# Transformer layer: latent attention, quantised feed-forward with low-rank adapters, layer normalisation

A Trainium2 kernel in raw Bass for eight cores, and a series of changes to it. Each change is traced through the code, then its result is given.

Five engine programs, `sp`, `pool`, `pe`, `act` and `dve`, run side by side and are ordered only by hand-written semaphore waits; SBUF tensors sit at fixed offsets and reuse bytes over time. `pe` first projects queries, keys and values, then walks score units per head pair while `act` takes exponentials, and the output projection with the first normalisation follows in 32 steps, with `moments`, `deviation`, `centred` and `normal` per block of 512 tokens. Feed-forward weights are loaded in 64 pieces, rounded to integers with `MAGIC`, and kept as bf16 in `RTF` and `RTP`. The feed-forward part runs over eight tiles of 256 tokens: `up`, a Gelu into `HH`, `down` and `adapter`, with column sums for the second normalisation built in `BK[6]` and `BK[7]`. `dve` turns those sums into mean and variance, and `sp` stores the finished blocks.

## The inputs

The reference program's inputs, by name, type and shape, before any split over the cores:

~~~text
L0_attn_x: float32 [8, 2048, 1024]
L0_attn_W_DQ: float32 [1024, 256]
L0_attn_W_UQ: float32 [256, 1024]
L0_attn_W_QR: float32 [256, 512]
L0_attn_W_DKV: float32 [1024, 256]
L0_attn_W_UK: float32 [256, 1024]
L0_attn_W_UV: float32 [256, 1024]
L0_attn_W_KR: float32 [1024, 32]
L0_attn_W_O: float32 [1024, 1024]
L0_ffn_W_fc: float32 [4096, 1024]
L0_ffn_b_fc: float32 [4096]
L0_ffn_A_fc: float32 [16, 1024]
L0_ffn_B_fc: float32 [4096, 16]
L0_ffn_W_proj: float32 [1024, 4096]
L0_ffn_b_proj: float32 [1024]
L0_ffn_A_proj: float32 [16, 4096]
L0_ffn_B_proj: float32 [1024, 16]
~~~

## The kernel

This version passes the check below. Parts that the changes do not touch are left out, as marked.

~~~python
import itertools
import math
import numpy as np
import concourse.bass as bass
import concourse.mybir as mybir
from concourse.bass_utils import run_bass_kernel_spmd
F32 = mybir.dt.float32
F16 = mybir.dt.float16
BF16 = mybir.dt.bfloat16
I8 = mybir.dt.int8
AF = mybir.ActivationFunctionType
ALU = mybir.AluOpType
AXX = mybir.AxisListType.X
S = 2048
D = 1024
H = 16
DH = 64
DHR = 32
DL = 256
DQK = DH + DHR
FF = 4096
RL = 16
MAGIC = 12582912.0
ISQ = 1.0 / math.sqrt(float(DQK))
TC = 256
NTC = S // TC
HI = math.exp(80.0 * ISQ)
LO = math.exp(-80.0 * ISQ)
NPAIR = 8
def pair_units():
    units = []
    for qb in range(4):
        for kt in range(4 * qb + 1):
            units.append((qb, [kt]))
        units += [(qb, [4 * qb + 3, 4 * qb + 1]), (qb, [4 * qb + 2])]
    return units
TILES = pair_units()
NU = len(TILES)
NG = NU * NPAIR
QB_END = [sum(1 for qb, _ in TILES if qb <= b) for b in range(4)]
LAG = 5
NPT = 8
NK = 64
def parts(u):
    qb, kts = TILES[u]
    out, o = [], 0
    for kt in kts:
        qlo = max(512 * qb, 128 * kt)
        out.append((kt, qlo, 512 * qb + 512 - qlo, o))
        o += out[-1][2]
    return out
def width(u):
    return sum(n for _, _, n, _ in parts(u))
def diagonal(u):
    qb, kts = TILES[u]
    return 128 * sum(kt >= 4 * qb for kt in kts)
CLIPS = list(itertools.accumulate(
    (diagonal(g % NU) > 0) + (width(g % NU) > diagonal(g % NU)) for g in range(NG)))
SCALE_AT = NG - 26
def block_end(n):
    return NU * (n // 4) + QB_END[n % 4] - 1
LN_AT = {block_end(n) + LAG: n for n in range(4 * NPAIR)}
EXP_AT = {g + 1: n for g, n in LN_AT.items()}
NORM_AT = {g + 2: n for g, n in LN_AT.items()}
NEXT_AT = (5, 12, 18, 29)
def score_items():
    items = []
    for c in range(NPAIR):
        for u in range(NU):
            items.append(("unit", NU * c + u, 0))
            if u in NEXT_AT and c + 1 < NPAIR:
                items.append(("next", c + 1, NEXT_AT.index(u)))
            if NU * c + u == SCALE_AT + 8:
                items.append(("scale", 0, 0))
    return items
ITEMS = score_items()
def build():
    nc = bass.Bass("TRN2", target_bir_lowering=False)
    def din(name, shape):
        return nc.dram_tensor(name, list(shape), F32, kind="ExternalInput")
# ... lines 81 to 100 left out
    out = nc.dram_tensor("out", [D, S], F32, kind="ExternalOutput")
    base = (nc.sbuf_base + 63) // 64 * 64
    def at(name, shape, dtype, off):
        size = shape[1] * mybir.dt.size(dtype)
        assert off % 32 == 0 and base + off + size <= nc.sbuf_top, name
        return nc.alloc_sbuf_tensor_at(name, list(shape), dtype, offset=base + off)
    XA = at("XA", [128, 8 * S], BF16, 0)
    def xa(i, tok, n):
        c = 4096 * (tok // 512) + 512 * i + tok % 512
        return XA[:, c:c + n]
    WQR = at("WQR", [128, 4 * H * DHR], BF16, 139776)
    WUV = at("WUV", [128, 2 * D], BF16, 143872)
    WDQ = at("WDQ", [128, 8 * DL], BF16, 147968)
    WDKV = at("WDKV", [128, 8 * DL], BF16, 152064)
    WKR = at("WKR", [128, 16 * DHR], BF16, 156160)
    RC = at("RC", [128, S], BF16, 157184)
    RDm = at("RDm", [128, S], BF16, 161280)
    RT = [at("RT%d" % i, [128, 512], BF16, 165376 + 1024 * i) for i in range(2)]
    CQ = at("CQ", [128, 2 * S], BF16, 32768)
    CKV = at("CKV", [128, 2 * S], BF16, 40960)
    QRt = at("QRt", [128, 4 * S], BF16, 49152)
    WUQ = at("WUQ", [128, 2 * D], BF16, 65536)
    WUK = at("WUK", [128, 2 * D], BF16, 69632)
    KRt = at("KRt", [32, S], BF16, 193024)
    QK = [at("QK%d" % b, [128, 4 * S], BF16, 73728 + 16384 * b) for b in range(2)]
    QH = [[QK[b][:, 2048 * i:2048 * i + 2048] for i in range(2)] for b in range(2)]
    KH = [[QK[b][:, 4096 + 2048 * i:6144 + 2048 * i] for i in range(2)] for b in range(2)]
    VP = at("VP", [128, 16 * D], BF16, 106496)
    PTB = [at("PT%d" % i, [128, 1024], BF16, 139264 + 2048 * i) for i in range(NPT)]
    RD = [at("RD%d" % i, [128, 512], F32, 155648 + 2048 * i) for i in range(2)]
    STG = at("STG", [128, 4096], F32, 176640)
    WOB = at("WOB", [128, 8 * D], BF16, 193024)
    TRI = at("TRI", [128, 512], BF16, 209408)
    ONES = at("ONES", [128, 64], BF16, 176128)
    QX = [at("QX%d" % i, [128, 1024], F32, 163840 + 4096 * i) for i in range(3)]
    XR = [at("XR%d" % i, [128, 4096], F32, 32768 + 16384 * i) for i in range(3)]
    AFT = at("AFT", [128, 1024], BF16, 81920)
    APT = at("APT", [128, 1024], BF16, 83968)
    BSF = at("BSF", [128, 1024], BF16, 86016)
    BSP = at("BSP", [128, 1024], BF16, 88064)
    RTF = at("RTF", [128, 32 * D], BF16, 90112)
    RTP = [at("RTP%d" % i, [128, 4096], BF16, o) for i, o in
           enumerate([163840, 49152, 57344, 65536, 73728, 32768, 40960, 155648])]
    YB = [at("YB%d" % i, [128, 512], BF16, 155648 + 1024 * i) for i in range(2)]
    YQ = [at("YQ%d" % i, [128, 512], BF16, 157696 + 1024 * i) for i in range(2)]
    RSC = [at("RSC%d" % i, [128, 512], F32, 159744 + 2048 * i) for i in range(2)]
    UPt = at("UPt", [128, TC], BF16, 172032)
    PTMP = [at("PTMP%d" % i, [128, TC], F32, 172544 + 1024 * i) for i in range(2)]
    TSQ = [at("TSQ%d" % i, [128, TC], BF16, 174592 + 512 * i) for i in range(2)]
    UO = at("UO", [128, 512], BF16, 175616)
    UZ = [at("UZ%d" % r, [128, 512], BF16, 185856 + 1024 * r) for r in range(4)]
    HH = at("HH", [128, 32 * TC], BF16, 193024)
    OST = [at("OST%d" % i, [128, TC], F32, 176640 + 1024 * i) for i in range(4)]
    OSX = [at("OSX%d" % i, [128, TC], F32, 193024 + 1024 * i) for i in range(8)]
    MB2 = at("MB2", [128, TC], F32, 180736)
    RS2 = at("RS2", [128, TC], F32, 181760)
    MXW = at("MXW", [128, 64], F32, 210432)
    MXT = at("MXT", [1, 256], F32, 159744)
    MX1 = at("MX1", [1, 64], F32, 211328)
    MXR = at("MXR", [128, 2], F32, 211584)
    SML = at("SML", [128, 16], F32, 211616)
    ONERF = at("ONERF", [1, 128], F32, 211680)
    ONEM = at("ONEM", [128, 128], BF16, 212192)
    BFCS = at("BFCS", [128, 32], F32, 212448)
    BPRS = at("BPRS", [128, 8], F32, 212576)
    MAGC = at("MAGC", [128, 1], F32, 212608)
    BIG = nc.alloc_psum_tensor("BIG", [128, 1024], F32)
    PSD = [nc.alloc_psum_tensor("PSD%d" % i, [128, 1024], F32) for i in range(2)]
    PSB = [PSD[0][:, 0:512], PSD[0][:, 512:1024], PSD[1][:, 0:512], PSD[1][:, 512:1024]] + \
        [nc.alloc_psum_tensor("PS%d" % i, [128, 512], F32) for i in (4, 5)]
    BK = [PSB[0], PSB[1], PSB[2], PSB[3], PSB[4], PSB[5], BIG[:, 0:512], BIG[:, 512:1024]]
    OB = [PSB[4], BIG[:, 0:512]]
    DB = [PSB[5], BIG[:, 512:1024]]
    UPB = [BK[0], BK[2], BK[3], BK[1], BK[4]]
    DNB = [BK[4], BK[5], BK[1]]
# ... lines 176 to 216 left out
    s_st1 = sem("s_st1")
    s_l1 = sem("s_l1")
    s_l1c = sem("s_l1c")
    s_l1n = sem("s_l1n")
# ... lines 221 to 226 left out
    s_uo = sem("s_uo")
    s_uz = sem("s_uz")
    s_fc = sem("s_fc")
    s_gelu = sem("s_gelu")
    s_upm = sem("s_upm")
    s_upt = sem("s_upt")
    s_pr = sem("s_pr")
    s_pa = sem("s_pa")
    s_y2 = sem("s_y2")
    s_sq2 = sem("s_sq2")
    s_stm = sem("s_stm")
    s_l2 = sem("s_l2")
    s_ln = sem("s_ln")
    s_rs = sem("s_rs")
    s_o1 = sem("s_o1")
    s_o2 = sem("s_o2")
    d_out = [sem("d_out%d" % i) for i in range(4)]
    groups = []
    for stage, nb in (("A", 0), ("A", 1), ("B", 0), ("A", 2), ("B", 1), ("A", 3), ("B", 2), ("B", 3)):
        if stage == "A":
            groups += [("kv", nb, 0), ("kv", nb, 1), ("q", nb, 0), ("q", nb, 1), ("kr", nb, 0)]
            continue
        for g in range(4):
            groups += [("qr", nb, g), ("qs", nb, g), ("v", nb, 2 * g), ("v", nb, 2 * g + 1)]
        groups += [("pq", nb, 0), ("pk", nb, 0)]
    ON_ACT = ("kv", "q", "v")
    ON_DVE = ("kr", "qr", "qs")
    acts = list(itertools.accumulate(1 if g[0] in ON_ACT else 0 for g in groups))
    dves = list(itertools.accumulate(1 if g[0] in ON_DVE else 0 for g in groups))
    def evicted(e, j):
        kind, nb, _ = groups[j]
        if kind in ON_ACT:
            e.wait_ge(s_eva, acts[j])
        elif kind in ON_DVE:
            e.wait_ge(s_evd, dves[j])
        elif kind == "pq":
            e.wait_ge(s_qcp, nb + 1)
        else:
            e.wait_ge(s_kcp, nb + 1)
    def piece(k):
        if k < 32:
            return wFCr[128 * k:128 * k + 128, :], RTF[:, 1024 * k:1024 * k + 1024], 0
        r = (k - 32) % 4
        return (wPRr[128 * (k - 32):128 * (k - 32) + 128, :],
                RTP[(k - 32) // 4][:, 1024 * r:1024 * r + 1024], 3)
    BUF = [k % 7 for k in range(32)] + [7, 8, 9, 10, 0, 1, 2, 3, 11, 12, 13, 14] + \
        [k % 4 for k in range(44, NK)]
    USE = [BUF[:k + 1].count(BUF[k]) for k in range(NK)]
    ON_SCALAR = range(7, 38)
    def slot_of(k):
        b = BUF[k]
        if b < 4:
            return STG[:, 1024 * b:1024 * b + 1024]
        if b < 7:
            return QX[b - 4][:, :]
        return XR[1 + (b - 7) // 4][:, 1024 * ((b - 7) % 4):1024 * ((b - 7) % 4) + 1024]
    def landed(e, k):
        e.wait_ge(d_qw[BUF[k]], 16 * USE[k])
    def quant_upto(dc):
        return min(NK, 56 + 3 * dc)
    def normal_of(s):
        md = {3: [0], 4: [1], 5: [2], 6: [3], 7: [4, 5], 0: [6, 7]}.get(s % 8, [])
        return (s - 9) // 8, md if s >= 11 else []
    def qk_of(b, i, nb):
        return QK[b][64 * i:64 * i + 64, :].rearrange("p (k h t) -> p k h t", k=2, h=2)[
            :, :, i, 512 * nb:512 * nb + 512]
    def released(e, j):
        kind, a, nb = ITEMS[j]
        if kind == "unit":
            e.wait_ge(s_exp, a + 1)
        elif kind == "next":
            e.wait_ge(s_qcp, 4 * a + nb + 1)
            e.wait_ge(s_kcp, 4 * a + nb + 1)
        else:
            e.wait_ge(s_sml, 1)
    def heads2(t, a, b):
        return t[:, 0:1024].rearrange("p (h x) -> p h x", h=2)[:, :, a:b]
    def y2(t, dc):
        return xa(dc, TC * t, TC)
    def sp(e):
        e.dma_start(BFCS[:, :], bFC[:, :]).then_inc(d_bias, 16)
# ... lines 308 to 312 left out
        def rotary(c):
            e.wait_ge(s_qro, 13 + c // 2)
            for i, lo in ((0, 64), (1, 32)):
                h = 2 * c + i
                e.dma_start(QK[c % 2][lo:lo + 32, 2048 * i:2048 * i + 2048],
                            QRt[32 * (h % 4):32 * (h % 4) + 32,
                                2048 * (h // 4):2048 * (h // 4) + 2048]).then_inc(d_qr[c % 2], 16)
# ... lines 320 to 327 left out
        for k in range(NK):
            if USE[k] > 1:
                e.wait_ge(s_q2, k - BUF[:k][::-1].index(BUF[k]))
            if BUF[k] in (7, 11):
                e.wait_ge(s_xt, 16 if BUF[k] == 7 else 24)
            e.dma_start(slot_of(k), piece(k)[0]).then_inc(d_qw[BUF[k]], 16)
        for n in range(8 * NTC):
            t, dc = n // 8, n % 8
            e.wait_ge(s_o2, n + 1)
            src = OSX[dc] if t == NTC - 1 else OST[n % 4]
            e.dma_start(out[128 * dc:128 * dc + 128, TC * t:TC * t + TC],
                        src[:, 0:TC]).then_inc(d_out[n % 4], 16)
        for i in range(4):
            e.wait_ge(d_out[i], 16 * 2 * NTC)
    def pool(e):
        def load(dst, src, done):
            e.dma_start(dst, src).then_inc(done, 16)
        load(WDKV[:, :], wDKV[:, :], d_w["dkv"])
        for i in range(4):
# ... lines 347 to 381 left out
        for dst, src in ((AFT, aFCp), (APT, aPRp), (BSF, bFCp), (BSP, bPRp)):
            e.wait_ge(s_qk, NG - 6)
            e.dma_start(dst[:, :], src[:, :]).then_inc(d_ad, 16)
        e.wait_ge(s_xt, 8)
        for o in range(0, 4096, 1024):
            e.dma_start(XR[0][:, o:o + 1024], xP[:, 12288 + o:13312 + o]).then_inc(d_x2[3], 16)
    def pe(e):
        for k, (kind, nb, m) in enumerate(groups):
# ... lines 390 to 407 left out
            else:
# ... lines 409 to 428 left out
                for l, (lhs, rhs) in enumerate(pairs):
                    mm = e.matmul(bank[:, 0:512], lhs, rhs, start=(l == 0), stop=(l == 1))
            mm.then_inc(s_mm0, 1)
        def scores(g, slot):
            c, u = g // NU, g % NU
            for i, rows in ((0, 96), (1, 128)):
                for kt, qlo, ext, at in parts(u):
                    for hf in range(2):
                        mm = e.matmul(
                            PSD[slot][64 * hf:64 * hf + 64, 512 * i + at:512 * i + at + ext],
                            KH[c % 2][i][0:rows, 128 * kt + 64 * hf:128 * kt + 64 * hf + 64],
                            QH[c % 2][i][0:rows, qlo:qlo + ext], start=True, stop=True)
            mm.then_inc(s_qk, 1)
        def produce(c, nb, slot):
            for k, (w, x) in enumerate(((WUQ, CQ), (WUK, CKV))):
                for l in range(2):
                    for i in range(2):
                        o = D * l + 128 * c + 64 * i
                        mm = e.matmul(PSD[slot][64 * i:64 * i + 64, 512 * k:512 * k + 512],
                                      w[:, o:o + 64],
                                      x[:, 2048 * l + 512 * nb:2048 * l + 512 * nb + 512],
                                      start=(l == 0), stop=(l == 1))
            mm.then_inc(s_prd, 1)
        def attend(g):
            c, u = g // NU, g % NU
# ... lines 454 to 466 left out
            for kt, qlo, ext, at in parts(u):
                lq = qlo - 512 * qb
                for i in range(2):
                    mm = e.matmul(DB[n % 2][64 * i:64 * i + 64, lq:lq + ext], ONES[:, :],
                                  PTB[g % NPT][:, 512 * i + at:512 * i + at + ext],
                                  start=first, stop=last)
            mm.then_inc(s_pv, 1)
        e.wait_ge(s_zero, 4)
        e.wait_ge(s_ones, 1)
        e.wait_ge(s_eva, acts[-1])
        e.wait_ge(s_evd, dves[-1])
        for j, (kind, a, nb) in enumerate(ITEMS):
# ... lines 479 to 493 left out
            else:
                e.wait_ge(s_mx1, 16)
                e.matmul(PSD[j % 2][:, 0:6], ONERF[0:1, :], MX1[0:1, 32:38], start=True,
                         stop=True).then_inc(s_smm, 1)
        for g in range(NG - LAG, NG):
            attend(g)
        def sums(s):
# ... lines 501 to 507 left out
            e.wait_ge(s_yc, s + 1)
            e.matmul(BK[bank][:, 0:512], ONEM[:, :], YB[s % 2][:, :],
                     start=(ds == 0), stop=(ds == 7))
            e.wait_ge(s_sq1, s + 1)
            e.matmul(BK[bank + 1][:, 0:512], ONEM[:, :], YQ[s % 2][:, :],
                     start=(ds == 0), stop=(ds == 7)).then_inc(s_st1, 1)
        def adapt(nb):
            if nb == 0:
                e.wait_ge(d_ad, 16 * 4)
                e.wait_ge(s_l1, 6)
            e.wait_ge(s_xt, 8 * nb + 8)
            for i in range(8):
                mm = e.matmul(BK[5 if nb == 0 else 3][:, 0:512], AFT[:, 128 * i:128 * i + 128],
                              xa(i, 512 * nb, 512), start=(i == 0), stop=(i == 7))
            mm.then_inc(s_um, 1)
        e.wait_ge(d_wo, 16 * 8)
        for s in range(32):
# ... lines 525 to 527 left out
            if s >= 4:
                e.wait_ge(s_y, s - 3)
            else:
                e.wait_ge(s_exp, NG)
            for hc in range(8):
                mm = e.matmul(BK[s % 4][:, 0:512],
                              WOB[:, 1024 * ds + 128 * hc:1024 * ds + 128 * hc + 128],
                              xa(hc, 512 * nb, 512), start=(hc == 0), stop=(hc == 7))
            mm.then_inc(s_wom, 1)
            if s >= 2:
                sums(s - 2)
            if s == 28:
                adapt(0)
        sums(30)
        sums(31)
        def statistics(t, dc):
            n = 8 * t + dc
            if dc == 0:
                if t:
                    e.wait_ge(s_l2, 3 * t)
                else:
                    e.wait_ge(s_sub, 32)
            e.wait_ge(s_y2, n + 1)
            e.matmul(BK[6][:, 0:TC], ONEM[:, :], y2(t, dc),
                     start=(dc == 0), stop=(dc == 7))
            e.wait_ge(s_sq2, n + 1)
            e.matmul(BK[7][:, 0:TC], ONEM[:, :], TSQ[n % 2][:, 0:TC],
                     start=(dc == 0), stop=(dc == 7)).then_inc(s_stm, 1)
        def up(t, oc):
            k = 32 * t + oc
            if t == 0:
                e.wait_ge(s_q2, oc + 1)
            if oc == 0:
                e.wait_ge(s_uo, 5 + 4 * (t // 2) if t else 1)
                e.wait_ge(s_xt, 8 * (t // 2) + 8)
                if t:
                    e.wait_ge(s_upt, t)
                else:
                    e.wait_ge(s_y, 32)
            if t and oc in (3, 4):
                e.wait_ge(s_pa, 8 * t - 5 + oc)
            elif oc == 4:
                e.wait_ge(s_sub, 24)
            if oc >= 5:
                e.wait_ge(s_gelu, k - 4)
            for i in range(8):
                e.matmul(UPB[oc % 5][:, 0:TC], RTF[:, 1024 * oc + 128 * i:1024 * oc + 128 * i + 128],
                         xa(i, TC * t, TC), start=(i == 0), stop=False)
            q, r, o = oc // 4, oc % 4, TC * (t % 2)
            if t:
                lhs, rhs = BSF[:, 128 * q:128 * q + 128], UZ[r][:, o:o + TC]
            else:
                rows = slice(32 * r, 32 * r + 16)
                lhs, rhs = BSF[rows, 128 * q:128 * q + 128], UO[rows, o:o + TC]
            e.matmul(UPB[oc % 5][:, 0:TC], lhs, rhs, start=False, stop=True).then_inc(s_fc, 1)
        def down(t, dc):
            n = 8 * t + dc
            if t == 0:
                e.wait_ge(s_q2, 32 + 4 * dc + 4)
            if dc >= 3:
                e.wait_ge(s_pa, n - 2)
            elif dc < 2 and t:
                e.wait_ge(s_pa, n - 1)
            for f in range(32):
                if dc == 0 and f >= 30:
                    e.wait_ge(s_gelu, 32 * t + f + 1)
                e.matmul(DNB[dc % 3][:, 0:TC], RTP[dc][:, 128 * f:128 * f + 128],
                         HH[:, TC * f:TC * f + TC], start=(f == 0), stop=False)
        def adapter(t, dc):
            e.wait_ge(s_upt, t + 1)
            e.matmul(DNB[dc % 3][:, 0:TC], BSP[:, 128 * dc:128 * dc + 128], UPt[:, 0:TC],
                     start=False, stop=True).then_inc(s_pr, 1)
        for t in range(NTC):
            for oc in range(32):
                up(t, oc)
                if t and oc == 1:
                    statistics(t - 1, 7)
            e.wait_ge(s_gelu, 32 * t + 30)
            down(t, 0)
            e.wait_ge(s_gelu, 32 * t + 32)
            for f in range(32):
                j = f % 4
                mm = e.matmul(BK[0][32 * j:32 * j + 32, 0:TC], APT[:, 32 * f:32 * f + 32],
                              HH[:, TC * f:TC * f + TC], start=(f < 4), stop=(f >= 28))
            mm.then_inc(s_upm, 1)
            down(t, 1)
            adapter(t, 0)
            adapter(t, 1)
            for dc in range(2, 8):
                down(t, dc)
                if dc == 2:
                    statistics(t, 0)
                    if t in (1, 3, 5):
                        adapt((t + 1) // 2)
                statistics(t, dc - 1)
                adapter(t, dc)
        statistics(NTC - 1, 7)
    def act(e):
        def logarithm(n):
            e.wait_ge(s_pv, block_end(n) + 1)
            if n >= 2:
                e.wait_ge(s_nrm, n - 1)
            e.activation(RD[n % 2][:, :], DB[n % 2][:, 0:512], AF.Ln).then_inc(s_dln, 1)
        def reciprocal(n):
            e.wait_ge(s_dln, n + 1)
            e.activation(RD[n % 2][:, :], RD[n % 2][:, :], AF.Exp, scale=-1.0).then_inc(s_rd, 1)
        def deviation(nb):
            rsc = RSC[nb % 2]
            e.wait_ge(s_l1, 2 * nb + 2)
            e.activation(rsc[:, :], rsc[:, :], AF.Ln).then_inc(s_l1n, 1)
            e.wait_ge(s_l1n, nb + 1)
            e.activation(rsc[:, :], rsc[:, :], AF.Exp, scale=-0.5).then_inc(s_l1r, 1)
        for k, (kind, nb, m) in enumerate(groups):
            bank = BK[k % 8]
            if kind in ON_ACT or kind == "pq":
                e.wait_ge(s_mm0, k + 1)
            if kind in ("kv", "q"):
                dst = CKV if kind == "kv" else CQ
                e.copy(dst[:, 2048 * m + 512 * nb:2048 * m + 512 * nb + 512],
                       bank[:, 0:512]).then_inc(s_eva, 1)
            elif kind == "v":
                o = D * (4 * nb + m // 2) + 512 * (m % 2)
                e.copy(VP[:, o:o + 512], bank[:, 0:512]).then_inc(s_eva, 1)
            elif kind == "pq":
                e.copy(QH[0][0][0:64, 512 * nb:512 * nb + 512], bank[0:64, 0:512])
                e.copy(QH[0][1][64:128, 512 * nb:512 * nb + 512],
                       bank[64:128, 0:512]).then_inc(s_qcp, 1)
        for j, (kind, a, nb) in enumerate(ITEMS):
            if kind == "unit":
                ext = width(a % NU)
# ... lines 658 to 672 left out
        def round_piece(k):
            sl = slot_of(k)
            landed(e, k)
            e.activation(sl, sl, AF.Identity, bias=MAGC[:, 0:1],
                         scale=SML[:, 0:1] if k < 32 else SML[:, 3:4]).then_inc(s_q1, 1)
        e.wait_ge(s_sml, 1)
        for s in range(32):
# ... lines 680 to 688 left out
            e.copy(YB[s % 2][:, :], y).then_inc(s_yc, 1)
            e.activation(YQ[s % 2][:, :], y, AF.Square).then_inc(s_sq1, 1)
            if s >= 3:
                round_piece(s + 4)
# ... lines 693 to 695 left out
        def deviations(t):
            e.wait_ge(s_l2, 3 * t + 3)
            e.activation(RS2[:, :], RS2[:, :], AF.Ln).then_inc(s_ln, 1)
            e.wait_ge(s_ln, t + 1)
            e.activation(RS2[:, :], RS2[:, :], AF.Exp, scale=-0.5).then_inc(s_rs, 1)
        e.wait_ge(d_bias, 32)
        for t in range(NTC):
            for oc in range(32):
                k = 32 * t + oc
                e.wait_ge(s_fc, k + 1)
                if t:
                    e.wait_ge(s_pr, 8 * t)
                e.activation(HH[:, TC * oc:TC * oc + TC], UPB[oc % 5][:, 0:TC], AF.Gelu,
                             bias=BFCS[:, oc:oc + 1], scale=SML[:, 2:3]).then_inc(s_gelu, 1)
            if t:
                deviations(t - 1)
            for dc in range(8):
                n = 8 * t + dc
                e.wait_ge(s_pr, n + 1)
                if n >= 2:
                    e.wait_ge(s_y2, n - 1)
                e.activation(PTMP[n % 2][:, 0:TC], DNB[dc % 3][:, 0:TC],
                             AF.Identity, bias=BPRS[:, dc:dc + 1],
                             scale=SML[:, 5:6]).then_inc(s_pa, 1)
                e.wait_ge(s_y2, n + 1)
                if n >= 2:
                    e.wait_ge(s_stm, n - 1)
                e.activation(TSQ[n % 2][:, 0:TC], y2(t, dc),
                             AF.Square).then_inc(s_sq2, 1)
        deviations(NTC - 1)
    def dve(e):
        def round_piece(k):
            landed(e, k)
            e.tensor_scalar(slot_of(k), slot_of(k), SML[:, 0:1] if k < 32 else SML[:, 3:4], MAGIC,
                            ALU.mult, ALU.add).then_inc(s_q1v, 1)
        def integers(k):
            if k in ON_SCALAR:
                e.wait_ge(s_q1, k - 6)
            else:
                e.wait_ge(s_q1v, k + 1 if k < 7 else k - 30)
            e.tensor_scalar(piece(k)[1], slot_of(k), MAGIC, None,
                            ALU.subtract).then_inc(s_q2, 1)
        def quant_step(k):
            if k < NK:
                round_piece(k)
            integers(k - 1)
# ... lines 742 to 745 left out
        e.memset(MAGC[:, :], MAGIC)
        e.memset(ONEM[:, :], 1.0 / 1024.0)
        e.memset(ONERF[0:1, :], 1.0)
        e.wait_ge(d_w["rc"], 16)
# ... lines 750 to 755 left out
        keys = queries = 0
        for k, (kind, nb, m) in enumerate(groups):
            bank = BK[k % 8]
            tok = slice(512 * nb, 512 * nb + 512)
            if kind in ON_DVE or kind == "pk":
                e.wait_ge(s_mm0, k + 1)
            if kind == "kr":
# ... lines 763 to 766 left out
                keys += 1
                e.tensor_mul(RT[0][0:32, :], bank[0:32, 0:512], RC[0:32, tok])
                e.tensor_mul(RT[1][0:32, :], bank[32:64, 0:512], RDm[32:64, tok]).then_inc(s_evd, 1)
                e.wait_ge(s_evd, dves[k])
                e.tensor_add(KRt[0:32, tok], RT[0][0:32, :], RT[1][0:32, :]).then_inc(s_kro, 1)
            elif kind == "qr":
# ... lines 773 to 775 left out
                queries += 1
                e.tensor_mul(RT[0][:, :], bank[:, 0:512], RC[:, tok]).then_inc(s_evd, 1)
            elif kind == "qs":
                e.tensor_mul(RT[1][:, :], bank[:, 0:512], RDm[:, tok]).then_inc(s_evd, 1)
                e.wait_ge(s_evd, dves[k])
                e.tensor_add(QRt[:, 2048 * m:2048 * m + 2048][:, tok], RT[0][:, :],
                             RT[1][:, :]).then_inc(s_qro, 1)
            elif kind == "pk":
                e.tensor_copy(KH[0][0][0:64, tok], bank[0:64, 0:512])
                e.tensor_copy(KH[0][1][64:128, tok], bank[64:128, 0:512]).then_inc(s_kcp, 1)
        def absmax(ci):
            e.wait_ge(d_ax[ci % 4], 16 * (ci // 4 + 1))
            e.tensor_reduce(MXW[:, ci:ci + 1], STG[:, 1024 * (ci % 4):1024 * (ci % 4) + 1024],
                            AXX, ALU.max, apply_absolute_value=True).then_inc(s_ax, 1)
        def normalise(n):
            c, qb = n // 4, n % 4
            e.wait_ge(s_rd, n + 1)
            e.tensor_mul(xa(c, 512 * qb, 512), OB[n % 2][:, 0:512], RD[n % 2][:, :]).then_inc(s_nrm, 1)
        def scale(m):
# ... lines 795 to 809 left out
                         MX1[0:1, c + 2:c + 3]).then_inc(s_mx1, 1)
            e.wait_ge(s_mx1, n + 5)
            for j, (src, f) in enumerate(((c + 1, 127.0), (c + 1, 254.0), (c, 1.0 / 127.0))):
                e.tensor_scalar(MX1[0:1, 32 + 3 * m + j:33 + 3 * m + j], MX1[0:1, src:src + 1], f,
                                None, ALU.mult).then_inc(s_mx1, 1)
        def moments(nb):
            bank, rsc = 4 + 2 * (nb % 2), RSC[nb % 2]
            e.wait_ge(s_st1, 8 * nb + 8)
            if nb >= 2:
                e.wait_ge(s_xt, 8 * nb - 8)
            e.tensor_copy(rsc[:, :], BK[bank][:, 0:512]).then_inc(s_l1c, 1)
            e.wait_ge(s_l1c, nb + 1)
            e.tensor_mul(rsc[:, :], rsc[:, :], rsc[:, :]).then_inc(s_l1, 1)
            e.wait_ge(s_l1, 2 * nb + 1)
            e.scalar_tensor_tensor(rsc[:, :], BK[bank + 1][:, 0:512], 1e-5, rsc[:, :], ALU.add,
                                   ALU.subtract).then_inc(s_l1, 1)
        def centred(nb, md):
            y = XR[nb % 3][:, 512 * md:512 * md + 512]
            if md == 0:
                e.wait_ge(s_l1r, nb + 1)
            e.tensor_sub(y, y, BK[4 + 2 * (nb % 2)][:, 0:512]).then_inc(s_sub, 1)
        def normal(nb, md):
            y = XR[nb % 3][:, 512 * md:512 * md + 512]
            e.wait_ge(s_sub, 8 * nb + md + 1)
            e.tensor_mul(xa(md, 512 * nb, 512), y, RSC[nb % 2][:, :]).then_inc(s_xt, 1)
        def factor(nb):
            e.wait_ge(s_um, nb + 1)
            if nb == 0:
                e.tensor_scalar(UO[:, :], BK[5][:, 0:512], SML[:, 1:2], None,
                                ALU.mult).then_inc(s_uo, 1)
            else:
                for r in range(4):
                    rows = slice(32 * r, 32 * r + 32)
                    e.tensor_scalar(UZ[r][rows, :], BK[3][rows, 0:512], SML[rows, 1:2], None,
                                    ALU.mult).then_inc(s_uo, 1)
        e.wait_ge(d_w["tri"], 16)
        for j, (kind, g, _) in enumerate(ITEMS):
            if j + 1 < len(ITEMS):
                then, c, nb = ITEMS[j + 1]
# ... lines 849 to 884 left out
        for s in range(32):
# ... lines 886 to 889 left out
            e.wait_ge(s_wom, s + 1)
            e.tensor_add(y, BK[s % 4][:, 0:512], y).then_inc(s_y, 1)
            mb, mds = normal_of(s)
            for md in mds:
# ... lines 894 to 921 left out
        def centre(t, dc):
            n = 8 * t + dc
            if t < NTC - 1:
                if n >= 4:
                    e.wait_ge(d_out[n % 4], 16 * (n // 4))
                o = OST[n % 4]
            else:
                o = OSX[dc]
            e.tensor_sub(o[:, 0:TC], y2(t, dc), MB2[:, :]).then_inc(s_o1, 1)
        def divide(t, dc):
            n = 8 * t + dc
            if dc == 0:
                e.wait_ge(s_rs, t + 1)
            e.wait_ge(s_o1, n + 1)
            o = OST[n % 4] if t < NTC - 1 else OSX[dc]
            e.tensor_mul(o[:, 0:TC], o[:, 0:TC], RS2[:, :]).then_inc(s_o2, 1)
        kq = 45
        for t in range(NTC):
            if t == 0:
                while kq <= quant_upto(-1):
                    quant_step(kq)
                    kq += 1
            e.wait_ge(s_upm, t + 1)
            if t:
                e.wait_ge(s_pr, 8 * t)
            e.tensor_scalar(UPt[:, 0:TC], BK[0][:, 0:TC], SML[:, 4:5], None,
                            ALU.mult).then_inc(s_upt, 1)
            for dc in range(8):
                n = 8 * t + dc
                if t == 0:
                    while kq <= quant_upto(dc):
                        quant_step(kq)
                        kq += 1
                e.wait_ge(s_pa, n + 1)
                if t and dc == 0:
                    e.wait_ge(s_stm, 8 * t)
                e.tensor_add(y2(t, dc), PTMP[n % 2][:, 0:TC], y2(t, dc)).then_inc(s_y2, 1)
                if t:
                    centre(t - 1, dc)
                    if dc:
                        divide(t - 1, dc - 1)
                if dc == 3 and t in (1, 3, 5):
                    factor((t + 1) // 2)
                if dc == 5 and t == 0:
                    for r in range(4):
                        e.memset(UZ[r][:, :], 0.0).then_inc(s_uz, 1)
                    e.wait_ge(s_uz, 4)
                    for r in range(4):
                        rows = slice(32 * r, 32 * r + 32)
                        e.tensor_copy(UZ[r][rows, :], UO[rows, :]).then_inc(s_uo, 1)
            if t:
                divide(t - 1, 7)
                e.wait_ge(s_o2, 8 * t)
            e.wait_ge(s_stm, 8 * t + 8)
            e.tensor_copy(MB2[:, :], BK[6][:, 0:TC]).then_inc(s_l2, 1)
            e.wait_ge(s_l2, 3 * t + 1)
            e.tensor_mul(RS2[:, :], MB2[:, :], MB2[:, :]).then_inc(s_l2, 1)
            e.wait_ge(s_l2, 3 * t + 2)
            e.scalar_tensor_tensor(RS2[:, :], BK[7][:, 0:TC], 1e-5, RS2[:, :], ALU.add,
                                   ALU.subtract).then_inc(s_l2, 1)
        for dc in range(8):
            centre(NTC - 1, dc)
        for dc in range(8):
            divide(NTC - 1, dc)
    with nc.Block("main") as blk:
        blk.sync(sp)
# ... lines 988 to 990 left out
        blk.gpsimd(pool)
    return nc
_HOST_CACHE = {}
def _host_constants():
    if "c" in _HOST_CACHE:
        return _HOST_CACHE["c"]
    inv = 10000.0 ** (-np.arange(0, DHR, 2, dtype=np.float64) / DHR)
    ang = np.arange(S, dtype=np.float64)[:, None] * inv[None, :]
# ... lines 999 to 1007 left out
    tri = np.tile(tri, (1, 4))
    _HOST_CACHE["c"] = (C32, D32, tri)
    return _HOST_CACHE["c"]
def kernel(L0_attn_x, L0_attn_W_DQ, L0_attn_W_UQ, L0_attn_W_QR, L0_attn_W_DKV,
           L0_attn_W_UK, L0_attn_W_UV, L0_attn_W_KR, L0_attn_W_O,
# ... lines 1013 to 1017 left out
    def beside(a):
        a = f32(a)
        return f32(a.reshape(-1, 128, a.shape[1]).transpose(1, 0, 2).reshape(128, -1))
    wqr, wkr = f32(L0_attn_W_QR), f32(L0_attn_W_KR)
    swap = np.arange(H * DHR) ^ 1
# ... lines 1023 to 1063 left out
~~~

## The check

Each version is built for the chip and then run in the instruction-level simulator with its race detector on. The run must end, and the outputs must be finite and agree with the reference within bounds. A version can fail by a data race (a PSUM bank conflict among them), a semaphore race, a deadlock, NaN or inf, wrong values, a read of memory that it has not written, or a refusal by the build. The simulator fills memory that was never written with NaN and refuses most reads of bytes that still belong to an earlier tile.

## Change 1, to the kernel above

~~~diff
--- before.py
+++ after.py
@@ -819,7 +819,7 @@
                 e.wait_ge(s_xt, 8 * nb - 8)
             e.tensor_copy(rsc[:, :], BK[bank][:, 0:512]).then_inc(s_l1c, 1)
             e.wait_ge(s_l1c, nb + 1)
-            e.tensor_mul(rsc[:, :], rsc[:, :], rsc[:, :]).then_inc(s_l1, 1)
+            e.tensor_mul(rsc[:, :], BK[bank][:, 0:512], rsc[:, :]).then_inc(s_l1, 1)
             e.wait_ge(s_l1, 2 * nb + 1)
             e.scalar_tensor_tensor(rsc[:, :], BK[bank + 1][:, 0:512], 1e-5, rsc[:, :], ALU.add,
                                    ALU.subtract).then_inc(s_l1, 1)
~~~

In `moments`, the in-place square of `rsc` becomes a product of `BK[bank]`, read from PSUM, and the copy of it in `rsc`. Two things are to be checked: whether `BK[bank]` still holds the finished sums, with no other engine accessing that bank, when `tensor_mul` reads it, and whether the copy into `rsc` has landed by then under the `s_l1c` wait.

`moments` opens with `e.wait_ge(s_st1, 8 * nb + 8)`, and `sums` adds one to `s_st1` on the second of its two matmuls per step, so both chains of the block are complete. Later on the same queue `centred(nb, md)` reads `BK[4 + 2 * (nb % 2)]`, the same bank. At `md` 0 it waits for `s_l1r`, which `deviation` raises only after `s_l1` is 2·nb+2, one increment past this `tensor_mul`. The bank must therefore already stay whole from `tensor_copy` to `centred`, and the new read lies between them. For the last two blocks, `up` waits for `s_sub` 24 before `BK[4]` and `statistics` for 32 before `BK[6]`. The PSUM page of the Trainium skill allows one PSUM tensor input per vector instruction; the other, `rsc`, is in SBUF.

The copy raises `s_l1c` once per block when it completes, and `e.wait_ge(s_l1c, nb + 1)` precedes the product, so `rsc` has landed. Bank and copy hold the same fp32 values, so the square is unchanged. The `s_l1` count stays at two per block, so `deviation` starts as it did.

Verdict: it passes the check.

Result: the version passed the check.

## Change 2, to the kernel above

This one passes the check and is taken as given; later changes start from it.

~~~diff
--- before.py
+++ after.py
@@ -151,6 +151,10 @@
     UZ = [at("UZ%d" % r, [128, 512], BF16, 185856 + 1024 * r) for r in range(4)]
     HH = at("HH", [128, 32 * TC], BF16, 193024)
     OST = [at("OST%d" % i, [128, TC], F32, 176640 + 1024 * i) for i in range(4)]
+    TSF = [at("TSF%d" % i, [128, TC], F32, o) for i, o in enumerate([184832, 189952])]
+    SUM = [at("SUM%d" % i, [128, TC], F32, 182784 + 1024 * i) for i in range(2)]
+    HI2 = [at("HI2_%d" % i, [128, TC], BF16, 190976 + 512 * i) for i in range(2)]
+    LO2 = [at("LO2_%d" % i, [128, TC], BF16, 192000 + 512 * i) for i in range(2)]
     OSX = [at("OSX%d" % i, [128, TC], F32, 193024 + 1024 * i) for i in range(8)]
     MB2 = at("MB2", [128, TC], F32, 180736)
     RS2 = at("RS2", [128, TC], F32, 181760)
~~~

## Change 3, on top of change 2

~~~diff
--- before.py
+++ after.py
@@ -240,6 +240,9 @@
     s_sq2 = sem("s_sq2")
     s_stm = sem("s_stm")
     s_l2 = sem("s_l2")
+    s_acc = sem("s_acc")
+    s_hi = sem("s_hi")
+    s_lo = sem("s_lo")
     s_ln = sem("s_ln")
     s_rs = sem("s_rs")
     s_o1 = sem("s_o1")
@@ -294,6 +297,9 @@
     def qk_of(b, i, nb):
         return QK[b][64 * i:64 * i + 64, :].rearrange("p (k h t) -> p k h t", k=2, h=2)[
             :, :, i, 512 * nb:512 * nb + 512]
+    def by_blocks(t):
+        return t in (0, NTC - 1)
+    STM = [0] + list(itertools.accumulate(8 if by_blocks(t) else 1 for t in range(NTC)))
     def released(e, j):
         kind, a, nb = ITEMS[j]
         if kind == "unit":
@@ -557,6 +563,14 @@
             e.wait_ge(s_sq2, n + 1)
             e.matmul(BK[7][:, 0:TC], ONEM[:, :], TSQ[n % 2][:, 0:TC],
                      start=(dc == 0), stop=(dc == 7)).then_inc(s_stm, 1)
+        def totals(t):
+            e.wait_ge(s_l2, 3 * t)
+            for i in range(2):
+                e.wait_ge(s_hi, 2 * t - 1 + i)
+                e.matmul(BK[6 + i][:, 0:TC], ONEM[:, :], HI2[i][:, :], start=True, stop=False)
+                e.wait_ge(s_lo, 2 * t - 1 + i)
+                mm = e.matmul(BK[6 + i][:, 0:TC], ONEM[:, :], LO2[i][:, :], start=False, stop=True)
+            mm.then_inc(s_stm, 1)
         def up(t, oc):
             k = 32 * t + oc
             if t == 0:
@@ -604,8 +618,10 @@
         for t in range(NTC):
             for oc in range(32):
                 up(t, oc)
-                if t and oc == 1:
-                    statistics(t - 1, 7)
+                if t == 1 and oc == 1:
+                    statistics(0, 7)
+                if t > 1 and oc == 6:
+                    totals(t - 1)
             e.wait_ge(s_gelu, 32 * t + 30)
             down(t, 0)
             e.wait_ge(s_gelu, 32 * t + 32)
@@ -619,11 +635,12 @@
             adapter(t, 1)
             for dc in range(2, 8):
                 down(t, dc)
-                if dc == 2:
-                    statistics(t, 0)
-                    if t in (1, 3, 5):
-                        adapt((t + 1) // 2)
-                statistics(t, dc - 1)
+                if dc == 2 and t in (1, 3, 5):
+                    adapt((t + 1) // 2)
+                if by_blocks(t):
+                    if dc == 2:
+                        statistics(t, 0)
+                    statistics(t, dc - 1)
                 adapter(t, dc)
         statistics(NTC - 1, 7)
     def act(e):
@@ -939,6 +956,22 @@
             e.wait_ge(s_o1, n + 1)
             o = OST[n % 4] if t < NTC - 1 else OSX[dc]
             e.tensor_mul(o[:, 0:TC], o[:, 0:TC], RS2[:, :]).then_inc(s_o2, 1)
+        def gather(t, dc):
+            n = 8 * t + dc
+            for i, src in ((0, y2(t, dc)), (1, TSF[n % 2][:, 0:TC])):
+                e.wait_ge(s_sq2 if i else s_y2, n + 1)
+                if dc:
+                    e.wait_ge(s_acc, 2 * (n - 8) - 1 + i)
+                    e.tensor_add(SUM[i][:, :], SUM[i][:, :], src).then_inc(s_acc, 1)
+                else:
+                    e.tensor_copy(SUM[i][:, :], src).then_inc(s_acc, 1)
+        def split(t):
+            for i in range(2):
+                e.wait_ge(s_acc, 16 * t - 1 + i)
+                e.tensor_copy(HI2[i][:, :], SUM[i][:, :]).then_inc(s_hi, 1)
+            for i in range(2):
+                e.wait_ge(s_hi, 2 * t - 1 + i)
+                e.tensor_sub(LO2[i][:, :], SUM[i][:, :], HI2[i][:, :]).then_inc(s_lo, 1)
         kq = 45
         for t in range(NTC):
             if t == 0:
@@ -958,12 +991,14 @@
                         kq += 1
                 e.wait_ge(s_pa, n + 1)
                 if t and dc == 0:
-                    e.wait_ge(s_stm, 8 * t)
+                    e.wait_ge(s_stm, STM[t])
                 e.tensor_add(y2(t, dc), PTMP[n % 2][:, 0:TC], y2(t, dc)).then_inc(s_y2, 1)
                 if t:
                     centre(t - 1, dc)
                     if dc:
                         divide(t - 1, dc - 1)
+                if dc and not by_blocks(t):
+                    gather(t, dc - 1)
                 if dc == 3 and t in (1, 3, 5):
                     factor((t + 1) // 2)
                 if dc == 5 and t == 0:
@@ -973,10 +1008,13 @@
                     for r in range(4):
                         rows = slice(32 * r, 32 * r + 32)
                         e.tensor_copy(UZ[r][rows, :], UO[rows, :]).then_inc(s_uo, 1)
+            if not by_blocks(t):
+                gather(t, 7)
+                split(t)
             if t:
                 divide(t - 1, 7)
                 e.wait_ge(s_o2, 8 * t)
-            e.wait_ge(s_stm, 8 * t + 8)
+            e.wait_ge(s_stm, STM[t + 1])
             e.tensor_copy(MB2[:, :], BK[6][:, 0:TC]).then_inc(s_l2, 1)
             e.wait_ge(s_l2, 3 * t + 1)
             e.tensor_mul(RS2[:, :], MB2[:, :], MB2[:, :]).then_inc(s_l2, 1)
~~~

For the middle token tiles, `gather` and `split` on the vector engine and `totals` on the tensor engine replace the per-block `statistics` matmuls, while `act` is left as it was. Two things are to be checked: whether every `s_stm` value that `act` waits for is reached under the new counts, and whether `TSF` holds the squares when `gather` reads it.

On PE, `statistics(0, 0)` to `statistics(0, 7)` bring `s_stm` to 8, and tile 1 adds one more through `totals(1)`, issued in the loop of t = 2. `act` keeps `e.wait_ge(s_stm, n - 1)`: n = 8 needs 7, n = 9 needs 8, n = 10 needs 9. The ninth increment needs `split(1)`, which follows `gather(1, 7)`, which waits for `s_sq2` 16, while `act` halted at n = 10 leaves `s_sq2` at 10. That circle is a real fault, but not the first one met.

`act` writes its squares to `TSQ[n % 2]`. The version it starts from only places `TSF`, and this diff adds one use of it, the read in `gather`. `TSF[0]` at 184832 lies 8192 bytes into `STG`, in the slot of weight pieces with `BUF` 2.

At t = 1, dc = 1, `gather(1, 0)` waits for `s_sq2` 9, which the square for n = 8 supplies, then copies `TSF[0]` into `SUM[1]`. DVE issues this before the dc = 2 addition that `act` needs as `s_y2` 11 ahead of its wait for 9. The read takes bytes of `STG`; on a chip, stale weights would enter `SUM[1]`.

Verdict: it reads memory that it has not written, or goes out of bounds.

Result: the version read memory that it had not written, or went out of bounds.

~~~text
RuntimeError: Attempt to read data for sbuf tensor TSF0_116 (id: 79) accessed memory that's potentially conflicting with
  - STG_72 (line 106, 
~~~

## Change 4, on top of change 2

~~~diff
--- before.py
+++ after.py
@@ -240,6 +240,9 @@
     s_sq2 = sem("s_sq2")
     s_stm = sem("s_stm")
     s_l2 = sem("s_l2")
+    s_acc = sem("s_acc")
+    s_hi = sem("s_hi")
+    s_lo = sem("s_lo")
     s_ln = sem("s_ln")
     s_rs = sem("s_rs")
     s_o1 = sem("s_o1")
@@ -294,6 +297,9 @@
     def qk_of(b, i, nb):
         return QK[b][64 * i:64 * i + 64, :].rearrange("p (k h t) -> p k h t", k=2, h=2)[
             :, :, i, 512 * nb:512 * nb + 512]
+    def by_blocks(t):
+        return t in (0, NTC - 1)
+    STM = [0] + list(itertools.accumulate(8 if by_blocks(t) else 1 for t in range(NTC)))
     def released(e, j):
         kind, a, nb = ITEMS[j]
         if kind == "unit":
@@ -557,6 +563,14 @@
             e.wait_ge(s_sq2, n + 1)
             e.matmul(BK[7][:, 0:TC], ONEM[:, :], TSQ[n % 2][:, 0:TC],
                      start=(dc == 0), stop=(dc == 7)).then_inc(s_stm, 1)
+        def totals(t):
+            e.wait_ge(s_l2, 3 * t)
+            for i in range(2):
+                e.wait_ge(s_hi, 2 * t - 1 + i)
+                e.matmul(BK[6 + i][:, 0:TC], ONEM[:, :], HI2[i][:, :], start=True, stop=False)
+                e.wait_ge(s_lo, 2 * t - 1 + i)
+                mm = e.matmul(BK[6 + i][:, 0:TC], ONEM[:, :], LO2[i][:, :], start=False, stop=True)
+            mm.then_inc(s_stm, 1)
         def up(t, oc):
             k = 32 * t + oc
             if t == 0:
@@ -604,8 +618,10 @@
         for t in range(NTC):
             for oc in range(32):
                 up(t, oc)
-                if t and oc == 1:
-                    statistics(t - 1, 7)
+                if t == 1 and oc == 1:
+                    statistics(0, 7)
+                if t > 1 and oc == 6:
+                    totals(t - 1)
             e.wait_ge(s_gelu, 32 * t + 30)
             down(t, 0)
             e.wait_ge(s_gelu, 32 * t + 32)
@@ -619,11 +635,12 @@
             adapter(t, 1)
             for dc in range(2, 8):
                 down(t, dc)
-                if dc == 2:
-                    statistics(t, 0)
-                    if t in (1, 3, 5):
-                        adapt((t + 1) // 2)
-                statistics(t, dc - 1)
+                if dc == 2 and t in (1, 3, 5):
+                    adapt((t + 1) // 2)
+                if by_blocks(t):
+                    if dc == 2:
+                        statistics(t, 0)
+                    statistics(t, dc - 1)
                 adapter(t, dc)
         statistics(NTC - 1, 7)
     def act(e):
@@ -722,10 +739,16 @@
                              AF.Identity, bias=BPRS[:, dc:dc + 1],
                              scale=SML[:, 5:6]).then_inc(s_pa, 1)
                 e.wait_ge(s_y2, n + 1)
-                if n >= 2:
-                    e.wait_ge(s_stm, n - 1)
-                e.activation(TSQ[n % 2][:, 0:TC], y2(t, dc),
-                             AF.Square).then_inc(s_sq2, 1)
+                if by_blocks(t):
+                    if dc >= 2:
+                        e.wait_ge(s_stm, STM[t] + dc - 1)
+                    e.activation(TSQ[n % 2][:, 0:TC], y2(t, dc),
+                                 AF.Square).then_inc(s_sq2, 1)
+                else:
+                    if n >= 10:
+                        e.wait_ge(s_acc, 2 * (n - 9))
+                    e.activation(TSF[n % 2][:, 0:TC], y2(t, dc),
+                                 AF.Square).then_inc(s_sq2, 1)
         deviations(NTC - 1)
     def dve(e):
         def round_piece(k):
@@ -939,6 +962,22 @@
             e.wait_ge(s_o1, n + 1)
             o = OST[n % 4] if t < NTC - 1 else OSX[dc]
             e.tensor_mul(o[:, 0:TC], o[:, 0:TC], RS2[:, :]).then_inc(s_o2, 1)
+        def gather(t, dc):
+            n = 8 * t + dc
+            for i, src in ((0, y2(t, dc)), (1, TSF[n % 2][:, 0:TC])):
+                e.wait_ge(s_sq2 if i else s_y2, n + 1)
+                if dc:
+                    e.wait_ge(s_acc, 2 * (n - 8) - 1 + i)
+                    e.tensor_add(SUM[i][:, :], SUM[i][:, :], src).then_inc(s_acc, 1)
+                else:
+                    e.tensor_copy(SUM[i][:, :], src).then_inc(s_acc, 1)
+        def split(t):
+            for i in range(2):
+                e.wait_ge(s_acc, 16 * t - 1 + i)
+                e.tensor_copy(HI2[i][:, :], SUM[i][:, :]).then_inc(s_hi, 1)
+            for i in range(2):
+                e.wait_ge(s_hi, 2 * t - 1 + i)
+                e.tensor_sub(LO2[i][:, :], SUM[i][:, :], HI2[i][:, :]).then_inc(s_lo, 1)
         kq = 45
         for t in range(NTC):
             if t == 0:
@@ -958,12 +997,14 @@
                         kq += 1
                 e.wait_ge(s_pa, n + 1)
                 if t and dc == 0:
-                    e.wait_ge(s_stm, 8 * t)
+                    e.wait_ge(s_stm, STM[t])
                 e.tensor_add(y2(t, dc), PTMP[n % 2][:, 0:TC], y2(t, dc)).then_inc(s_y2, 1)
                 if t:
                     centre(t - 1, dc)
                     if dc:
                         divide(t - 1, dc - 1)
+                if dc and not by_blocks(t):
+                    gather(t, dc - 1)
                 if dc == 3 and t in (1, 3, 5):
                     factor((t + 1) // 2)
                 if dc == 5 and t == 0:
@@ -973,10 +1014,13 @@
                     for r in range(4):
                         rows = slice(32 * r, 32 * r + 32)
                         e.tensor_copy(UZ[r][rows, :], UO[rows, :]).then_inc(s_uo, 1)
+            if not by_blocks(t):
+                gather(t, 7)
+                split(t)
             if t:
                 divide(t - 1, 7)
                 e.wait_ge(s_o2, 8 * t)
-            e.wait_ge(s_stm, 8 * t + 8)
+            e.wait_ge(s_stm, STM[t + 1])
             e.tensor_copy(MB2[:, :], BK[6][:, 0:TC]).then_inc(s_l2, 1)
             e.wait_ge(s_l2, 3 * t + 1)
             e.tensor_mul(RS2[:, :], MB2[:, :], MB2[:, :]).then_inc(s_l2, 1)
~~~

For the middle token tiles, `act` writes squares to `TSF`, `gather` and `split` sum and split them, and `totals` replaces the per-block `statistics` matmuls. Two things are to be checked: whether the `s_acc` wait in `act` keeps each `TSF` buffer until `gather` has read it, and whether the `s_stm` waits match the `STM` counts without a cycle between PE, `act` and `dve`.

`gather` for block n adds two to `s_acc`, starting at n = 8, so it ends at 2(n − 7); its second increment is on the instruction that reads `TSF[n % 2]`. Before overwriting that buffer `act` waits for 2(n − 9), the end of `gather` for n − 2. `s_sq2` rises once per block in both branches, so `gather`'s wait for n + 1 means that the square has landed. The first write, at n = 8, follows the wait for `s_pr` 8, hence `down(0, 7)` and `s_q2` 64: every weight piece in `STG` has been consumed.

`STM` is 0, 8, 9, 10, 11, 12, 13, 14, 22. PE supplies eight for tile 0, one per `totals(1)` to `totals(6)`, and eight for tile 7. In tiles 0 and 7, from dc = 2 on, `act` waits for `STM[t] + dc - 1`, the count after `statistics(t, dc - 2)`, the previous reader of that `TSQ` buffer; the first two squares of tile 7 follow `deviations(6)`, whose wait for `s_l2` 21 lies past `s_stm` 8.

At the end of middle tile t, DVE waits for `totals(t)`, issued after `up(t + 1, 6)`. That needs Gelu results 0 and 1 of tile t + 1, which `act` makes before `deviations(t)`, and `split(t)`, already issued. The squares that `gather` waits for precede those that `act` holds back for `s_acc`, so no circle closes.

Verdict: it passes the check.

Result: the version passed the check.
